# A change to a kernel

A Trainium2 kernel in Tile. Each change is traced through the code before it is run; then its result is given, and at the end why.

## The inputs

From the reference program:

~~~python
kernel_name = 'mk_seq_preln_d2_jaxref_r8_3889a9'
~~~

The reference program's inputs, by name, type and shape:

~~~text
L0_attn_x: float32 [4, 512, 256]
L0_attn_w_project: float32 [768, 256]
L0_attn_w_out: float32 [256, 256]
L0_ffn_router_w: float32 [2048, 256]
L0_ffn_router_b: float32 [2048]
L0_ffn_expert_w: float32 [8, 256, 256]
L0_ffn_expert_b: float32 [8, 256]
L1_attn_w_qkv: float32 [3072, 256]
L1_attn_w_proj: float32 [256, 2048]
L1_ffn_gate_W_packed: int32 [2048, 128]
L1_ffn_gate_scales: float32 [2048, 8]
L1_ffn_up_W_packed: int32 [2048, 128]
L1_ffn_up_scales: float32 [2048, 8]
L1_ffn_down_W_packed: int32 [256, 1024]
L1_ffn_down_scales: float32 [256, 64]
~~~

## The kernel

This version passes the check below. Parts that the changes do not touch are left out, as marked.

~~~python
from contextlib import ExitStack
import concourse.bass as bass
import concourse.tile as tile
from concourse import mybir
from concourse._compat import with_exitstack
from concourse.masks import make_identity
F32 = mybir.dt.float32
BF16 = mybir.dt.bfloat16
I32 = mybir.dt.int32
AF = mybir.ActivationFunctionType
ALU = mybir.AluOpType
AX = mybir.AxisListType
PSUM = bass.MemoryType.PSUM
P = 128
HID = 256
NS, NB = 4, 512
NT = 16
NC = 4
NBLK = 4
# ... lines 20 to 22 left out
NE = 8
NKV, HPK = 4, 4
SCALE1 = 1.0 / (128.0**0.5)
NJ = 8
@with_exitstack
def tile_transformer(
    ctx: ExitStack,
# ... lines 30 to 34 left out
    bias: bass.AP,
# ... lines 36 to 38 left out
    gate_w: bass.AP,
    gate_s: bass.AP,
    up_w: bass.AP,
    up_s: bass.AP,
    down_w: bass.AP,
    down_s: bass.AP,
    out: bass.AP,
):
    nc = tc.nc
    const = ctx.enter_context(tc.tile_pool(name="const", bufs=1))
    xres = const.tile([P, NT, HID], F32, name="xres")
    def load_x(j):
        nc.sync.dma_start(
            out=xres[:, 4 * j : 4 * j + 4, :], in_=x[:, 4 * j : 4 * j + 4, :]
        )
    for t, eng in ((0, nc.sync), (2, nc.scalar)):
        eng.dma_start(out=xres[:, t : t + 2, :], in_=x[:, t : t + 2, :])
    in_order = ctx.enter_context(ExitStack())
    order = {mybir.EngineType.PE, mybir.EngineType.DVE, mybir.EngineType.Pool}
    in_order.enter_context(tc.manual_schedule(engines=order))
    ident = const.tile([P, P], F32, name="ident")
    make_identity(nc, ident)
    eps_t = const.tile([P, 1], F32, name="eps_t")
    nc.vector.memset(eps_t, EPS)
    half_t = const.tile([P, 1], F32, name="half_t")
    nc.vector.memset(half_t, 0.5)
    mask32 = const.tile([P, 32], F32, name="mask32")
    nc.vector.tensor_reduce(
        mask32, ident.rearrange("p (t b) -> p b t", b=32), AX.X, ALU.add
    )
    fold8 = const.tile([P, 8], F32, name="fold8")
    nc.vector.tensor_reduce(
        fold8, ident.rearrange("p (t b) -> p b t", b=8), AX.X, ALU.add
    )
    mask8 = const.tile([P, NS, 8], F32, name="mask8")
    nc.vector.tensor_copy(mask8, fold8.unsqueeze(1).to_broadcast([P, NS, 8]))
    dn = ctx.enter_context(ExitStack())
    ps_dn = dn.enter_context(tc.tile_pool(name="dn", bufs=2, space=PSUM))
    w_ffn0 = ctx.enter_context(ExitStack())
    wa = w_ffn0.enter_context(tc.tile_pool(name="w_ffn0", bufs=1, side="right"))
    rw = wa.tile([P, 2, NE, HID], F32, name="rw")
    ew = wa.tile([P, 2, NE, HID], F32, name="ew")
    bp = wa.tile([P, 512], BF16, name="bp")
    sel = wa.tile([P, 8, P], BF16, name="sel")
    b1 = w_ffn0.enter_context(tc.tile_pool(name="f0_1", bufs=1, side="right"))
    b2 = w_ffn0.enter_context(tc.tile_pool(name="f0_2", bufs=2, side="right"))
    slot = 0
    def need(engine, cost, gap=0, cond=None):
        return engine, cost, gap, cond
    class Stream:
        def __init__(self, gen):
            self.gen, self.last = gen, slot
            self.next = next(gen, None)
        def ready(self, left):
            if self.next is None:
                return False
            engine, cost, gap, cond = self.next
            return left[engine] > 0 and slot >= self.last + gap and (cond is None or cond())
        def go(self):
            engine, cost = self.next[:2]
            self.last = slot
            self.next = next(self.gen, None)
            return engine, cost
    streams = []
    left = {"PE": 0.0, "DVE": 0.0}
    def fill(**budget):
        nonlocal slot
        slot += 1
        for engine, b in budget.items():
            left[engine] = min(left[engine], 0.0) + b
        again = True
        while again:
            again = False
            for stream in list(streams):
                while stream.ready(left):
                    engine, cost = stream.go()
                    left[engine] -= cost
                    again = True
                if stream.next is None:
                    streams.remove(stream)
    def rsqrt_guess(out, var, pool, n):
        v = pool.tile([P, 4], F32, tag="rs_v", name=f"rs_v{n}")
        i = pool.tile([P, 4], I32, tag="rs_i", name=f"rs_i{n}")
        nc.vector.tensor_scalar(v, var, EPS, None, ALU.add)
        nc.vector.tensor_scalar(i, v.bitcast(I32), 1, None, ALU.logical_shift_right)
        nc.vector.tensor_scalar(
            out.bitcast(I32), i, -1.0, float(0x5F3759DF), ALU.mult, ALU.add
        )
        return v
    def rsqrt_steps(eng, out, v, pool, n):
# ... lines 129 to 139 left out
        eng.tensor_tensor(out, out, u, ALU.mult)
    normed = []
    def norm_pieces(j, pool, small, out, deinterleave=False, eng=None, cond=None):
        yield need("DVE", 1.0, cond=lambda: not normed and (cond is None or cond()))
        normed.append(j)
        st = small.tile([P, 4, 6], F32, tag="ln_st", name=f"ln_st{j}")
        mv = small.tile([P, 4, 2], F32, tag="ln_mv", name=f"ln_mv{j}")
        rs = small.tile([P, 4], F32, tag="ln_rs", name=f"ln_rs{j}")
        for t in range(4):
            if t == 2:
                yield need("DVE", 1.0)
            nc.vector.bn_stats(st[:, t, :], xres[:, 4 * j + t, :])
            nc.vector.bn_aggr(mv[:, t, :], st[:, t, :])
        eng = eng or nc.gpsimd
        yield need("DVE", 0.6 if eng is nc.gpsimd else 2.6)
        v = rsqrt_guess(rs, mv[:, :, 1], small, j)
        rsqrt_steps(eng, rs, v, small, j)
        xn = pool.tile([P, 4, HID], F32, tag="xn", name=f"xn{j}")
        for t in range(4):
            if t % 2 == 0:
                yield need("DVE", 0.9, 2 if not t and eng is nc.gpsimd else 0)
            src, dst = xres[:, 4 * j + t, :], xn[:, t, :]
            if deinterleave:
                src = src.rearrange("p (k two) -> p two k", two=2)
                dst = dst.rearrange("p (two k) -> p two k", two=2)
            nc.vector.tensor_scalar(
                dst, src, mv[:, t, 0:1], rs[:, t : t + 1], ALU.subtract, ALU.mult
            )
        out.append(xn)
    def layernorm(j, pool, small, deinterleave=False):
        out = []
        for _ in norm_pieces(j, pool, small, out, deinterleave, nc.vector):
            pass
        normed.clear()
        return out[0]
    def transposed(xn, hc, ps_pool, tag, name):
        ps = ps_pool.tile([P, 4, P], F32, tag=tag, name=name)
        for t in range(4):
            nc.tensor.transpose(ps[:, t, :], xn[:, t, hc * P : (hc + 1) * P], ident)
        return ps
    def normed_T(j, pool, small, ps_pool, tag, deinterleave=False, out_pool=None):
        xn = layernorm(j, pool, small, deinterleave)
        xT = (out_pool or pool).tile([P, 2, 512], F32, tag="xT", name=f"xT{j}")
        for hc in range(2):
            ps = transposed(xn, hc, ps_pool, tag, f"xT_ps{j}_{hc}")
            nc.scalar.copy(xT[:, hc, :], ps.rearrange("p t q -> p (t q)"))
        return xT
    def add_residual(g, ps):
        nc.vector.tensor_tensor(xres[:, g, :], xres[:, g, :], ps, ALU.add)
    xTs = {}
    def dense(ps, g, w, pair, bias_at):
        nc.tensor.matmul(
            ps, lhsT=sel[:, bias_at + pair, :], rhs=bp, start=True, stop=False
        )
        xT = xTs[g // 4]
        for hc in range(2):
            nc.tensor.matmul(
                ps, lhsT=xT[:, hc, (g % 4) * P : (g % 4 + 1) * P],
                rhs=w[:, hc, 2 * pair : 2 * pair + 2, :].rearrange("p e o -> p (e o)"),
# ... lines 199 to 204 stand in the diff
        yield from norm_pieces(b, b1, b2, out, cond=lambda: b < 2 or done in halves)
        xT = b2.tile([P, 2, 512], F32, tag="xT", name=f"xT{b}")
        for hc in range(2):
            yield need("PE", 0.5, 1 - hc)
            ps = transposed(out[0], hc, ps_dn, "dn", f"xT_ps{b}_{hc}")
            nc.scalar.copy(xT[:, hc, :], ps.rearrange("p t q -> p (t q)"))
# ... lines 211 to 216 stand in the diff
                    "PE", 1.85,
                    cond=lambda g=g, at=(g - 0.9 + 0.22 * pair if g > 1 else 0.0):
                    g // 4 in xTs and (g < 2 or g - 2 in weights) and made() >= at,
                )
                if not pair:
# ... lines 222 to 232 stand in the diff
                    "PE", 1.85,
                    cond=lambda h=h, pair=pair: h in weights and weights[h][1] < slot
                    and (pair < 2 or (h, 0) in added) and (pair or not h or (h - 1, 1) in added)
                    and (made() >= h + 1 + 0.22 * pair or not logits),
                )
                c = weights[h][0]
                if pair % 2 == 0:
# ... lines 240 to 245 stand in the diff
                if pair % 2:
                    halves[h, pair // 2] = part, slot
    steps_made = 0
    def made():
        return steps_made / 17
    def counted(pieces):
        nonlocal steps_made
        for piece in pieces:
            yield piece
            steps_made += 1
    added = set()
    def addition_pieces():
        for g in range(NT):
            for half in range(2):
                yield need(
                    "DVE", 1.55,
                    cond=lambda k=(g, half): k in halves and halves[k][1] < slot,
                )
                part = halves[g, half][0]
                tt = nc.vector.tensor_tensor
                tt(part[:, 0:2], part[:, 0:2], part[:, 2:4], ALU.add)
                tt(part[:, 0], part[:, 0], part[:, 1], ALU.add)
                tt(xres[:, g, :], xres[:, g, :], part[:, 0], ALU.add)
                added.add((g, half))
    def weight_pieces():
        tt, stt = nc.vector.tensor_tensor, nc.vector.scalar_tensor_tensor
        for g in range(NT):
            yield need("DVE", 1.25, cond=lambda: g in logits and logits[g][1] < slot)
            d = logits[g][0]
            hi4 = b1.tile([P, 4, HID], F32, tag="hi4", name=f"hi4_{g}")
            lo4 = b1.tile([P, 4, HID], F32, tag="lo4", name=f"lo4_{g}")
            m2 = b1.tile([P, HID], F32, tag="m2", name=f"m2_{g}")
            gap = b1.tile([P, HID], F32, tag="gap", name=f"gap_{g}")
            th = b1.tile([P, HID], F32, tag="th", name=f"th_{g}")
            w1 = b1.tile([P, HID], F32, tag="w1", name=f"w1_{g}")
            c1 = b2.tile([P, NE], F32, tag="c1", name=f"c1_{g}")
            sums = b2.tile([P, NE + 1], F32, tag="sums", name=f"sums_{g}")
            tt(hi4, d[:, 0:4], d[:, 4:8], ALU.max)
            yield need("DVE", 1.25)
            tt(lo4, d[:, 0:4], d[:, 4:8], ALU.min)
            yield need("DVE", 1.4)
            lo2, hi2 = lo4[:, 0:2], lo4[:, 2:4]
            tt(lo2, lo2, lo4[:, 2:4], ALU.max)
            tt(hi2, hi4[:, 0:2], hi4[:, 2:4], ALU.max)
            yield need("DVE", 1.4)
            tt(hi4[:, 0:2], hi4[:, 0:2], hi4[:, 2:4], ALU.min)
            tt(lo2, lo2, hi4[:, 0:2], ALU.max)
            yield need("DVE", 1.7)
            tt(gap, hi2[:, 0], hi2[:, 1], ALU.min)
            tt(m2, lo2[:, 0], lo2[:, 1], ALU.max)
            tt(m2, m2, gap, ALU.max)
            tt(gap, hi2[:, 0], hi2[:, 1], ALU.max)
            tt(gap, gap, m2, ALU.subtract)
            nc.scalar.activation(th, gap, AF.Tanh, scale=0.5)
            nc.scalar.activation(w1, th, AF.Identity, bias=half_t, scale=0.5)
            for e in (0, 4):
                yield need("DVE", 1.25)
                tt(
                    d[:, e : e + 4], d[:, e : e + 4],
                    m2.unsqueeze(1).to_broadcast([P, 4, HID]), ALU.subtract,
                )
            yield need("DVE", 0.7, 1)
            owing = b2.tile([P, HID], F32, tag="owing", name=f"owing_{g}_")
            nc.vector.tensor_scalar(gap, gap, 0.0, -1.0, ALU.is_equal, ALU.mult)
            stt(owing, th, -1.0, gap, ALU.add, ALU.add)
            nc.vector.memset(sums[:, NE : NE + 1], 0.0)
            for e in range(NE):
                spare = b2.tile([P, HID], BF16, tag="spare", name=f"spare_{g}_{e}")
                nc.scalar.activation(
                    spare, owing, AF.Relu, scale=-1.0, accum_out=sums[:, e : e + 1]
                )
                yield need("DVE", 0.95)
                junk = b2.tile([P, HID], BF16, tag="junk", name=f"junk_{g}_{e}")
                stt(junk, d[:, e], 0.0, w1, ALU.is_gt, ALU.mult, accum_out=c1[:, e : e + 1])
                if e < NE - 1:
                    less = b2.tile([P, HID], F32, tag="owing", name=f"owing_{g}_{e}")
                    stt(less, d[:, e], 0.0, owing, ALU.is_equal, ALU.add)
                    owing = less
            yield need("DVE", 0.3, 1)
            tt(sums[:, :NE], sums[:, :NE], sums[:, 1:], ALU.subtract)
            stt(c1, sums[:, :NE], 0.5, c1, ALU.mult, ALU.add)
            weights[g] = c1, slot
            del logits[g]
    with ExitStack() as l0:
        w0 = l0.enter_context(tc.tile_pool(name="w_l0", bufs=1))
        a1 = l0.enter_context(tc.tile_pool(name="l0_1", bufs=1))
        a2 = l0.enter_context(tc.tile_pool(name="l0_2", bufs=2))
        a3 = l0.enter_context(tc.tile_pool(name="l0_3", bufs=3))
        ps_sc = l0.enter_context(tc.tile_pool(name="l0_sc", bufs=5, space=PSUM))
        ps_mm = l0.enter_context(tc.tile_pool(name="l0_mm", bufs=1, space=PSUM))
        wp = w0.tile([P, 2, 768], F32, name="wp")
# ... lines 337 to 348 stand in the diff
                to = va.shape[1] if j == NBLK - 1 else (j + 1) * per_block
                nc.gpsimd.memset(va[:, j * per_block : to], 1.0)
                nc.gpsimd.memset(keys[96:97], 1.0)
            elif i:
                nc.gpsimd.memset(keys[32 * i - 32 : 32 * i - 31], 1.0)
            else:
                nc.gpsimd.memset(keys, 0.0)
        nc.vector.memset(va[:, :per_block], 1.0)
        nc.gpsimd.tensor_copy(
            qk[:, :, 0].rearrange("p g s q -> p g (s q)"),
            shift_row.unsqueeze(1).to_broadcast([P, 4, 512]),
        )
        nc.gpsimd.memset(qk[:, :, NBLK].rearrange("p g s q -> p g (s q)"), 0.0)
        ident_h = w0.tile([P, P], BF16, name="ident_h")
        nc.gpsimd.tensor_copy(ident_h, ident)
        later = w0.tile([P, P], BF16, name="later")
        nc.gpsimd.memset(later, 0.0)
        nc.gpsimd.affine_select(
            out=later, in_=later, compare_op=ALU.is_ge, fill=NEG,
            base=0, pattern=[[-1, P]], channel_multiplier=1,
        )
        bs = a3.tile([P, 512], F32, tag="pt", name="bs")
        nc.vector.memset(bs, 0.0)
        for i in range(3):
            nc.sync.dma_start(out=bs[32 * i : 32 * i + 8, :], in_=bias)
        def blanks(xn):
# ... lines 375 to 378 left out
            nc.gpsimd.memset(qk[:, :, NBLK + 1].rearrange("p g s q -> p g (s q)"), 0.0)
# ... lines 380 to 386 left out
            nc.gpsimd.tensor_tensor(br, bs, bh, ALU.subtract)
            nc.gpsimd.tensor_copy(bh, br)
            nc.gpsimd.tensor_copy(bp[32:64], bh[32:64])
            nc.gpsimd.tensor_tensor(br, br, bh, ALU.subtract)
            nc.gpsimd.tensor_copy(bp[64:96], br[64:96])
            for i in range(8):
                nc.gpsimd.tensor_copy(sel[:, i, :], mask32[:, i : i + 1].to_broadcast([P, P]))
        def load_pair(w, dram, n):
            hc, e = divmod(n, 4)
            tc.keep_in_program_order(
                nc.sync.dma_start(
                    out=w[:, hc, 2 * e : 2 * e + 2],
                    in_=dram[hc * P : (hc + 1) * P, 2 * e : 2 * e + 2],
                )
            )
        def project(j, xT, half, stage, i):
            at = 256 * (1 - i) + 128 * half
            ps = ps_dn.tile([P, 512], F32, tag="dn", name=f"qk_ps{j}_{half}_{i}")
            for hc in range(2):
                nc.tensor.matmul(
                    ps, lhsT=wp[:, hc, at : at + P],
# ... lines 408 to 410 left out
            if i:
                to = 4 + j % 2
# ... lines 413 to 421 left out
        def values(j, xT, s):
            ps = ps_dn.tile([P, 2, HID], F32, tag="dn", name=f"v_ps{j}_{s}")
# ... lines 424 to 429 left out
            at = j * per_block
            to = va[:, at : at + per_block].rearrange("p (s h d) -> p s h d", s=NS, d=17)
# ... lines 432 to 434 left out
        def prepare(j):
# ... lines 436 to 439 left out
            xT = a1.tile([P, 2, NS, P], F32, tag="xT0", name=f"xT0_{j}")
# ... lines 441 to 471 left out
        NBT = len(batches)
# ... lines 473 to 478 left out
            tiles = [ps_sc.tile([P, 512], F32, tag="sc", name=f"s1_{n}_{h}") for h in range(4)]
# ... lines 480 to 488 left out
        def mask(n):
# ... lines 490 to 492 left out
            for ps in tiles:
                for b in range(nb):
                    to = b * nk + j * P
# ... lines 496 to 506 left out
            ps = ps_mm.tile([P, 4, P], F32, tag="mm", name=f"mxT_{n}")
# ... lines 508 to 515 left out
        def powers(n):
            j, s, gs = batches[n]
            nk, nb = (j + 1) * P, len(gs)
            tiles = [ps_sc.tile([P, 512], F32, tag="sc", name=f"s2_{n}_{h}") for h in range(4)]
            for b, g in enumerate(gs):
                for c in range(j + 1):
                    at = b * nk + c * P
# ... lines 523 to 530 left out
            for pair in range(2):
# ... lines 532 to 536 left out
                last = pt[:, :, : nb * nk].rearrange("p h (b k) -> p h b k", b=nb)[
# ... lines 538 to 540 left out
                if nb == 1:
                    last, pattern = last[:, :, 0], [[0, 2], [1, P]]
# ... lines 543 to 548 left out
        def mixed(n):
            j, s, gs = batches[n]
            nb = len(gs)
            av = ps_dn.tile([P, 4, P], F32, tag="dn", name=f"av_{n}")
            for b, g in enumerate(gs):
                for c in range(j + 1):
                    for r in range(4):
                        at = c * per_block + (s * NH0 + 4 * g + r) * 17
# ... lines 557 to 567 left out
        def divided(j, s):
            yield need("PE", 0.5, 1)
            avs = avs_of.pop((j, s))
            ps = ps_dn.tile([P, NH0, 32], F32, tag="dn", name=f"av_T{j}_{s}")
# ... lines 572 to 585 left out
            ps = ps_dn.tile([P, 2, P], F32, tag="dn", name=f"oq_T{j}_{s}")
# ... lines 587 to 593 left out
            for t in (0, 2):
                yield need("PE", 1.75, 1)
                ps = ps_dn.tile([P, 2, HID], F32, tag="dn", name=f"o0_{j}_{t}")
                for i in range(2):
                    for k in range(2):
                        nc.tensor.matmul(
# ... lines 600 to 603 left out
                            rhs=wo[:, k, :], start=k == 0, stop=k == 1,
                        )
                yield need("DVE", 0.7, 1)
                both = xres[:, 4 * j + t : 4 * j + t + 2, :]
                nc.vector.tensor_tensor(both, both, ps, ALU.add)
            streams.insert(len(streams) - experts_from, Stream(hidden_pieces(j)))
        ps = ps_mm.tile([P, 4, P], F32, tag="mm", name="idle")
# ... lines 611 to 616 left out
        for piece in prepare(0):
            pass
        nc.sync.dma_start(out=wo, in_=w_out.rearrange("(k p) o -> p k o", p=P))
        greatest(0)
        mask(0)
        streams += [
            Stream(addition_pieces()), Stream(counted(weight_pieces())), Stream(result_pieces()),
            Stream(logit_pieces()),
        ]
        experts_from = 4
        for n in range(NBT):
            j, s, gs = batches[n]
            if (not n or batches[n - 1][0] != j) and j + 1 < NBLK:
                inputs = Stream(prepare(j + 1))
                streams.insert(0, inputs)
            if n + 1 < NBT and batches[n + 1][0] != j:
                while inputs.next is not None:
                    fill(PE=2.0, DVE=2.0)
            with tc.high_priority(offset=AHEAD):
                if n + 1 < NBT:
                    greatest(n + 1)
                shift(n)
                if n + 1 < NBT:
                    mask(n + 1)
            fill(PE=(4.0, 2.0, 1.8, 1.6)[j], DVE=2.6)
            with tc.high_priority(offset=AHEAD):
                if n:
                    mixed(n - 1)
                powers(n)
            if n and batches[n - 1][2][-1] == 3:
                streams.insert(0, Stream(divided(*batches[n - 1][:2])))
            fill(PE=(4.0, 2.4, 2.2, 2.0)[j], DVE=2.6)
            if n < 8:
                w, dram = (rw, router_w) if n < 4 else (ew, expert_w)
                load_pair(w, dram, 2 * n % 8)
                load_pair(w, dram, 2 * n % 8 + 1)
            if 1 <= n < 11:
                blank(2 + (n - 1) // 5, (n - 1) % 5)
            if n in (2, 6):
                load_x(n // 4 + 2)
        mixed(NBT - 1)
        last = Stream(divided(*batches[NBT - 1][:2]))
# ... lines 659 to 701 stand in the diff
        for hc in range(2):
            nc.sync.dma_start(out=wqkv[:, hc], in_=w_qkv[hc * P : (hc + 1) * P])
        wpj = wb.tile([P, NKV * HPK, HID], F32, name="wpj")
# ... lines 705 to 719 stand in the diff
                        start=hc == 0, stop=hc == 1,
# ... lines 721 to 740 stand in the diff
                    nc.tensor.matmul(
# ... lines 742 to 790 stand in the diff
                    r = slice(32 * c, 32 * c + 32)
# ... lines 792 to 875 stand in the diff
                    th = d3.tile([P, 512], F32, tag="th", name=f"th_{n}")
                    nc.scalar.activation(sq, gp, AF.Square)
                    nc.vector.tensor_scalar(sq, sq, 0.044715, 1.0, ALU.mult, ALU.add)
                    nc.vector.tensor_tensor(sq, sq, gp, ALU.mult)
                    nc.scalar.activation(th, sq, AF.Tanh, scale=0.7978845608028654)
                    nc.vector.scalar_tensor_tensor(th, th, 1.0, gp, ALU.add, ALU.mult)
# ... lines 882 to 887 stand in the diff
                ps = ps_o.tile([P, HID], F32, tag="o", name=f"y_{j}_{t}")
                for c in range(2 * NJ):
                    nc.tensor.matmul(
                        ps, lhsT=it[:, c // 2, c % 2, t * P : (t + 1) * P],
                        rhs=wd[:, c // 2, c % 2, :], start=c == 0, stop=c == 2 * NJ - 1,
                    )
                add_residual(4 * j + t, ps)
            nc.sync.dma_start(
                out=out[:, 4 * j : 4 * j + 4, :], in_=xres[:, 4 * j : 4 * j + 4, :]
            )
        pending = None
        for j in range(NBLK):
            it = inner(j)
            if pending is not None:
                down(*pending)
            pending = (j, it)
        down(*pending)
def kernel(**inputs):
    import numpy as np
    import concourse.bacc as bacc
    from concourse.bass_utils import run_bass_kernel_spmd
    a = {k: np.asarray(v) for k, v in inputs.items()}
    def inner_units(m):
        m = m.reshape(*m.shape[:-1], NJ, P, 2)
        return np.swapaxes(m, -1, -2)
    laid = {
        "x": a["L0_attn_x"].reshape(NS, NT, NC, 8, HID).transpose(2, 0, 3, 1, 4)
        .reshape(P, NT, HID),
        "w_project": a["L0_attn_w_project"].T,
        "w_out": a["L0_attn_w_out"].T,
        "router_w": a["L0_ffn_router_w"].reshape(HID, NE, HID).transpose(2, 1, 0),
        "bias": np.concatenate(
            [
                a["L0_ffn_router_b"].reshape(HID, NE).T.reshape(4, 512),
# ... lines 922 to 925 left out
        "w_qkv": a["L1_attn_w_qkv"].T.reshape(HID, NKV, HPK + 2, P),
        "w_proj": a["L1_attn_w_proj"].T,
        "gate_w": inner_units(a["L1_ffn_gate_W_packed"].T),
        "gate_s": inner_units(a["L1_ffn_gate_scales"].T).reshape(8, 2048),
        "up_w": inner_units(a["L1_ffn_up_W_packed"].T),
        "up_s": inner_units(a["L1_ffn_up_scales"].T).reshape(8, 2048),
        "down_w": a["L1_ffn_down_W_packed"].T.reshape(NJ, P, HID),
        "down_s": a["L1_ffn_down_scales"].T.reshape(NJ, 8, HID),
# ... lines 934 to 936 left out
    for name, m in laid.items():
        m = np.ascontiguousarray(m)
        arrays[f"in_{name}"] = m
        args.append(
            nc.dram_tensor(
                f"in_{name}", m.shape, mybir.dt.from_np(m.dtype), kind="ExternalInput"
            ).ap()
        )
    args.append(nc.dram_tensor("out_0", (P, NT, HID), F32, kind="ExternalOutput").ap())
# ... lines 946 to 950 left out
~~~

## The check

Each version is built for the chip and then run in the instruction-level simulator with its race detector on. The run must end, and the outputs must be finite and agree with the reference within bounds. A version can fail by a data race, a semaphore race, a deadlock, NaN or inf, wrong values, a read of memory that it has not written, or a refusal by the build. The simulator fills memory that was never written with NaN and refuses most reads of bytes that still belong to an earlier tile. Tile gives a tile its slot at its first write; tiles of one tag take their slots in the order in which the code first writes them, while other ready work may be reordered; a deadlock over slots is found when the kernel is built. The race detector takes semaphore waits and drains, with what follows from them, as order. Queue order serves between TensorE's matmuls and transposes, except in the row-tile case below; on another engine it does not order a compute instruction's write after an earlier compute instruction's read, whatever the distance. It also counts as data races, when nothing orders them, two engines on one PSUM bank and 32-partition quadrant, reads included; two matmuls from different row tiles of one tiling mode into one bank and quadrant; and two Pool instructions in which different Q7 cores both read or both write the same 16 partitions, the cores being counted from each operand's start partition. A wait on an engine's compute instruction covers its earlier compute instructions. Most reads of SBUF or PSUM bytes last written under another tensor's name are refused, padding included.

## Change 1, to the kernel above

~~~diff
--- before.py
+++ after.py
@@ -199,6 +199,7 @@
                 start=False, stop=hc == 1,
             )
     logits, weights, halves = {}, {}, {}
+    products_left = 8 * NT
     def hidden_pieces(b):
         out = []
         done = (4 * b - 5, 1)
@@ -211,6 +212,7 @@
         normed.clear()
         xTs[b] = xT
     def logit_pieces():
+        nonlocal products_left
         for g in range(NT):
             for pair in range(4):
                 yield need(
@@ -222,11 +224,13 @@
                     lg = b2.tile([P, NE, HID], F32, tag="lg", name=f"lg{g}")
                 ps = ps_dn.tile([P, 512], F32, tag="dn", name=f"lg_ps{g}_{pair}")
                 dense(ps, g, rw, pair, 0)
+                products_left -= 1
                 nc.scalar.copy(
                     lg[:, 2 * pair : 2 * pair + 2, :].rearrange("p e o -> p (e o)"), ps
                 )
             logits[g] = lg, slot
     def result_pieces():
+        nonlocal products_left
         for h in range(NT):
             for pair in range(4):
                 yield need(
@@ -240,6 +244,7 @@
                     part = b1.tile([P, 4, HID], F32, tag="part", name=f"part{h}_{pair}")
                 ps = ps_dn.tile([P, 2, HID], F32, tag="dn", name=f"eo{h}_{pair}")
                 dense(ps.rearrange("p e o -> p (e o)"), h, ew, pair, 4)
+                products_left -= 1
                 for i in range(2):
                     e = 2 * pair + i
                     nc.scalar.mul(part[:, e % 4], ps[:, i], c[:, e : e + 1])
@@ -337,12 +342,12 @@
         for hc in range(2):
             eng = nc.sync if hc else nc.scalar
             eng.dma_start(out=wp[:, hc, :], in_=w_project[hc * P : (hc + 1) * P, :])
-        wo = w0.tile([P, 2, HID], F32, name="wo")
         shift_row = mask32[:, 0:1]
         qk = w0.tile([P, 4, NBLK + 2, NS, P], F32, name="qk")
         maxes = [w0.tile([P, 4, 4, 32], F32, name=f"mx{i}") for i in range(2)]
         va = w0.tile([P, NBLK * NS * NH0 * 17 + 15], F32, name="va")
         per_block = NS * NH0 * 17
+        wo = w0.tile([P, 2, HID], F32, name="wo")
         def blank(j, i):
             keys = qk[:, :, j].rearrange("p g s q -> p g (s q)")
             if i == 4:
@@ -659,43 +664,37 @@
         streams.insert(0, last)
         while last.next is not None:
             fill(PE=2.0, DVE=2.6)
-        in_order.close()
-    def dequant(pool, n, packed, scales, low, high):
-        shape = list(low.shape)
-        wi = pool.tile(shape, I32, tag="dq_w", name=f"dq_w{n}")
-        sc = pool.tile(shape, F32, tag="dq_s", name=f"dq_s{n}")
-        nc.sync.dma_start(out=wi, in_=packed)
-        for b in range(8):
-            nc.sync.dma_start(out=sc[16 * b : 16 * b + 16], in_=scales(b))
-        for half, dst in enumerate((low, high)):
-            mi = pool.tile(shape, I32, tag="dq_m", name=f"dq_m{n}_{half}")
-            si = pool.tile(shape, I32, tag="dq_i", name=f"dq_i{n}_{half}")
-            a = pool.tile(shape, F32, tag="dq_a", name=f"dq_a{n}_{half}")
-            b_ = pool.tile(shape, F32, tag="dq_b", name=f"dq_b{n}_{half}")
-            if half:
-                nc.vector.tensor_scalar(
-                    mi, wi, 4, 7, ALU.logical_shift_right, ALU.bitwise_and
-                )
-                nc.vector.tensor_scalar(
-                    si, wi, 4, 8, ALU.logical_shift_right, ALU.bitwise_and
-                )
-            else:
-                nc.vector.tensor_scalar(mi, wi, 7, None, ALU.bitwise_and)
-                nc.vector.tensor_scalar(si, wi, 8, None, ALU.bitwise_and)
-            nc.vector.scalar_tensor_tensor(a, mi, 4.0, mi, ALU.max, ALU.add)
-            nc.vector.tensor_scalar(b_, mi, 6.0, 2.0, ALU.max, ALU.mult)
-            nc.vector.scalar_tensor_tensor(a, a, -16.0, b_, ALU.add, ALU.add)
-            nc.vector.tensor_scalar(b_, si, -0.125, 0.5, ALU.mult, ALU.add)
-            nc.vector.tensor_tensor(a, a, b_, ALU.mult)
-            nc.vector.tensor_tensor(dst, a, sc, ALU.mult)
-    def dequant_in(pool, name, w, s, dst, q):
-        dequant(
-            pool, f"{name}{q}",
-            w[:, q].rearrange("p a k -> p (a k)"),
-            lambda b: s[b : b + 1, q * 256 : (q + 1) * 256].to_broadcast([16, 256]),
-            dst[:, 0, q].rearrange("p a k -> p (a k)"),
-            dst[:, 1, q].rearrange("p a k -> p (a k)"),
+    def dequant_pieces(pool, once, n, packed, scales, to):
+        wi = pool.tile([P, 2, HID], I32, tag="dq_w", name=f"dq_w{n}")
+        sc = pool.tile([P, 2, HID], F32, tag="dq_s", name=f"dq_s{n}")
+        for i in range(2):
+            nc.sync.dma_start(out=wi[:, i], in_=packed[i])
+            for b in range(8):
+                nc.sync.dma_start(out=sc[16 * b : 16 * b + 16, i], in_=scales[i](b))
+        mi = once.tile([P, 2, 2, HID], I32, tag="dq_m", name=f"dq_m{n}")
+        si = once.tile([P, 2, 2, HID], I32, tag="dq_i", name=f"dq_i{n}")
+        a = once.tile([P, 2, 2, HID], F32, tag="dq_a", name=f"dq_a{n}")
+        over = once.tile([P, 2, 2, HID], F32, tag="dq_b", name=f"dq_b{n}")
+        sign = once.tile([P, 2, 2, HID], F32, tag="dq_c", name=f"dq_c{n}")
+        ts, stt, tt = (
+            nc.vector.tensor_scalar, nc.vector.scalar_tensor_tensor, nc.vector.tensor_tensor
         )
+        yield need("DVE", 0.9)
+        ts(mi[:, :, 0], wi, 7, None, ALU.bitwise_and)
+        ts(mi[:, :, 1], wi, 4, 7, ALU.logical_shift_right, ALU.bitwise_and)
+        nc.scalar.activation(over, mi, AF.Relu, bias=minus_12, scale=2.0)
+        yield need("DVE", 0.9)
+        ts(si[:, :, 0], wi, 8, None, ALU.bitwise_and)
+        ts(si[:, :, 1], wi, 4, 8, ALU.logical_shift_right, ALU.bitwise_and)
+        nc.scalar.activation(sign, si, AF.Identity, bias=half_t, scale=-0.125)
+        yield need("DVE", 1.25)
+        stt(a, mi, 4.0, mi, ALU.max, ALU.add)
+        yield need("DVE", 1.25)
+        stt(a, a, -4.0, over, ALU.add, ALU.add)
+        yield need("DVE", 1.25)
+        tt(a, a, sign, ALU.mult)
+        yield need("DVE", 1.3)
+        tt(to, a, sc.unsqueeze(2).to_broadcast([P, 2, 2, HID]), ALU.mult)
     with ExitStack() as l1:
         wb = l1.enter_context(tc.tile_pool(name="w_l1", bufs=1))
         wqkv = wb.tile([P, 2, NKV, HPK + 2, P], F32, name="wqkv")
@@ -705,15 +704,27 @@
         nc.sync.dma_start(out=wpj, in_=w_proj.rearrange("(e p) h -> p e h", p=P))
         c1 = l1.enter_context(tc.tile_pool(name="l1_1", bufs=1))
         c2 = l1.enter_context(tc.tile_pool(name="l1_2", bufs=2))
-        ps_mm = l1.enter_context(tc.tile_pool(name="l1_mm", bufs=4, space=PSUM))
+        ps_a = l1.enter_context(tc.tile_pool(name="l1_a", bufs=4, space=PSUM))
         ps_y = l1.enter_context(tc.tile_pool(name="l1_y", bufs=1, space=PSUM))
         seen = mask8.rearrange("p s b -> p (s b)").unsqueeze(1).to_broadcast([P, 16, 32])
+        minus_12 = wb.tile([P, 1], F32, name="minus_12")
+        nc.gpsimd.memset(minus_12, -12.0)
         state = {}
-        def start_block(j):
-            xT = normed_T(j, c1, c1, ps_mm, "mm")
-            v = c1.tile([P, 4, NKV, P], F32, tag="v", name=f"v{j}")
+        def into_T(out, to, name):
+            for hc in range(2):
+                yield need("PE", 0.5, 1 - hc)
+                ps = transposed(out[0], hc, ps_dn, "dn", f"{name}_ps{hc}")
+                nc.scalar.copy(to[:, hc, :], ps.rearrange("p t q -> p (t q)"))
+            normed.clear()
+        def start_pieces(j):
+            out = []
+            yield from norm_pieces(j, c1, c1, out, cond=lambda: (4 * j + 3, 1) in added)
+            xT = c2.tile([P, 2, 512], F32, tag="xT", name=f"xT1_{j}")
+            yield from into_T(out, xT, f"xT1_{j}")
+            v = c2.tile([P, 4, NKV, P], F32, tag="v", name=f"v{j}")
             for t in range(4):
-                ps = ps_mm.tile([P, 512], F32, tag="mm", name=f"v1_ps{j}_{t}")
+                yield need("PE", 1.75, 0 if t else 1)
+                ps = ps_dn.tile([P, 512], F32, tag="dn", name=f"v1_ps{j}_{t}")
                 for hc in range(2):
                     nc.tensor.matmul(
                         ps, lhsT=xT[:, hc, t * P : (t + 1) * P], rhs=wqkv[:, hc, :, HPK + 1, :],
@@ -721,20 +732,24 @@
                     )
                 nc.scalar.copy(v[:, t].rearrange("p k d -> p (k d)"), ps)
             state[j] = xT, v, []
-        def probs(j, kv):
-            xT, _, _ = state[j]
-            n = f"{j}_{kv}"
-            qT = c1.tile([P, HPK, 512], F32, tag="qT", name=f"qT{n}")
-            kT = c1.tile([P, 512], F32, tag="kT", name=f"kT1_{n}")
-            for h in range(HPK + 1):
-                ps = ps_mm.tile([P, 512], F32, tag="mm", name=f"qk1_ps{n}_{h}")
-                for hc in range(2):
-                    nc.tensor.matmul(
-                        ps, lhsT=wqkv[:, hc, kv, h, :], rhs=xT[:, hc, :],
-                        start=hc == 0, stop=hc == 1,
-                    )
-                nc.scalar.copy(kT if h == HPK else qT[:, h, :], ps)
-            ps = ps_mm.tile([P, 4, HPK, 32], F32, tag="mm", name=f"s_{n}")
+        def project1(p, h):
+            j, kv = divmod(p, NKV)
+            xT = state[j][0]
+            if not h:
+                qT = c1.tile([P, HPK, 512], F32, tag="qT", name=f"qT{p}")
+                kT = c1.tile([P, 512], F32, tag="kT", name=f"kT1_{p}")
+                state["qk"] = qT, kT
+            qT, kT = state["qk"]
+            ps = ps_dn.tile([P, 512], F32, tag="dn", name=f"qk1_ps{p}_{h}")
+            for hc in range(2):
+                nc.tensor.matmul(
+                    ps, lhsT=wqkv[:, hc, kv, h, :], rhs=xT[:, hc, :],
+                    start=hc == 0, stop=hc == 1,
+                )
+            nc.scalar.copy(kT if h == HPK else qT[:, h, :], ps)
+        def score(p):
+            qT, kT = state.pop("qk")
+            ps = ps_dn.tile([P, 4, HPK, 32], F32, tag="dn", name=f"s1_{p}")
             for t in range(4):
                 for c in range(NC):
                     at = t * P + 32 * c
@@ -742,49 +757,50 @@
                         ps[32 * c : 32 * c + 32, t], lhsT=kT[:, at : at + 32],
                         rhs=qT[:, :, at : at + 32], start=True, stop=True,
                     )
-            sm = c1.tile([P, 16, 32], F32, tag="sm", name=f"sm{n}")
+            state["s"] = ps
+        def softmax_1(p):
+            ps = state.pop("s")
+            sm = c1.tile([P, 16, 32], F32, tag="sm", name=f"sm{p}")
             nc.vector.transpose(
                 sm.rearrange("p i k -> p (i k)"), ps.rearrange("p t h q -> p (t h q)")
             )
             nc.vector.tensor_tensor(sm, sm, seen, ALU.mult)
-            sc = c2.tile([P, 16, 4], F32, tag="sc", name=f"sc{n}")
+            sc = c1.tile([P, 16, 4], F32, tag="sc", name=f"sc{p}")
             nc.vector.tensor_reduce(
                 sc.rearrange("p i s -> p (i s)"),
                 sm.rearrange("p i (s b) -> p (i s) b", b=8), AX.X, ALU.add,
             )
-            mx = c2.tile([P, 16], F32, tag="mx", name=f"mx1_{n}")
-            sub = c2.tile([P, 16, 4], F32, tag="sub", name=f"sub{n}")
-            ex = c2.tile([P, 16, 4], F32, tag="ex", name=f"ex{n}")
-            pr = c2.tile([P, 16, 4], F32, tag="pr", name=f"pr{n}")
+            mx = c1.tile([P, 16], F32, tag="mx", name=f"mx1_{p}")
+            ex = c1.tile([P, 16, 4], F32, tag="ex", name=f"ex{p}")
             nc.vector.tensor_reduce(mx, sc, AX.X, ALU.max)
             nc.vector.tensor_tensor(
-                sub, sc, mx.unsqueeze(2).to_broadcast([P, 16, 4]), ALU.subtract
-            )
-            nc.scalar.activation(ex, sub, AF.Exp, scale=SCALE1)
+                sc, sc, mx.unsqueeze(2).to_broadcast([P, 16, 4]), ALU.subtract
+            )
+            nc.scalar.activation(ex, sc, AF.Exp, scale=SCALE1)
+            state["ex"] = ex, mx
+        def softmax_2(p):
+            ex, mx = state.pop("ex")
             nc.vector.tensor_reduce(mx, ex, AX.X, ALU.add)
             nc.vector.reciprocal(mx, mx)
             nc.vector.tensor_tensor(
-                pr, ex, mx.unsqueeze(2).to_broadcast([P, 16, 4]), ALU.mult
-            )
-            return pr
-        def mix(j, kv, pr):
-            _, v, ys = state[j]
-            if not kv:
-                for i in range(2):
-                    ys.append(ps_y.tile([P, 2, HID], F32, tag=f"y{i}", name=f"o1_{j}_{i}"))
-            n = f"{j}_{kv}"
-            full = c1.tile([P, 16, NS, 8], F32, tag="full", name=f"full{n}")
+                ex, ex, mx.unsqueeze(2).to_broadcast([P, 16, 4]), ALU.mult
+            )
+            full = c1.tile([P, 16, NS, 8], F32, tag="full", name=f"full{p}")
             nc.vector.tensor_tensor(
                 full.rearrange("p i s b -> p (i s) b"),
-                pr.rearrange("p i s -> p (i s)").unsqueeze(2).to_broadcast([P, 64, 8]),
+                ex.rearrange("p i s -> p (i s)").unsqueeze(2).to_broadcast([P, 64, 8]),
                 fold8.unsqueeze(1).to_broadcast([P, 64, 8]), ALU.mult,
             )
-            pT = c1.tile([P, 4, HPK, 32], F32, tag="pT", name=f"pT{n}")
+            pT = c1.tile([P, 4, HPK, 32], F32, tag="pT", name=f"pT{p}")
             nc.vector.transpose(
                 pT.rearrange("p t h q -> p (t h q)"), full.rearrange("p i s b -> p (i s b)")
             )
+            state["p"] = pT
+        def mix(p):
+            j, kv = divmod(p, NKV)
+            v, pT = state[j][1], state.pop("p")
             avs = [
-                ps_mm.tile([P, 4, HPK, 32], F32, tag="mm", name=f"a_{n}_{c}") for c in range(NC)
+                ps_a.tile([P, 4, HPK, 32], F32, tag="a", name=f"a_{p}_{c}") for c in range(NC)
             ]
             for t in range(4):
                 for c in range(NC):
@@ -792,84 +808,119 @@
                     nc.tensor.matmul(
                         avs[c][:, t], lhsT=v[r, t, kv, :], rhs=pT[r, t], start=True, stop=True
                     )
-            oT = c2.tile([P, HPK, 512], F32, tag="oT", name=f"oT{n}")
+            oT = c2.tile([P, HPK, 512], F32, tag="oT", name=f"oT{p}")
             oq = oT.rearrange("p h (t c q) -> p c t h q", c=NC, q=32)
             for c in range(NC):
                 nc.scalar.copy(oq[:, c], avs[c])
+            state["o"] = oT
+        def output(p, t):
+            j, kv = divmod(p, NKV)
+            ys = state[j][2]
+            if not kv and t % 2 == 0:
+                ys.append(ps_y.tile([P, 2, HID], F32, tag=f"y{t // 2}", name=f"o1_{j}_{t}"))
             last = kv == NKV - 1
+            for h in range(HPK):
+                nc.tensor.matmul(
+                    ys[t // 2][:, t % 2], lhsT=state["o"][:, h, t * P : (t + 1) * P],
+                    rhs=wpj[:, HPK * kv + h, :],
+                    start=kv == 0 and h == 0 and t % 2 == 0,
+                    stop=last and h == HPK - 1 and t % 2 == 1,
+                )
+        def residuals(j):
+            for i in range(2):
+                both = xres[:, 4 * j + 2 * i : 4 * j + 2 * i + 2, :]
+                nc.vector.tensor_tensor(both, both, state[j][2][i], ALU.add)
+        def first_pieces(xT):
+            out = []
+            yield from norm_pieces(0, c1, c1, out, deinterleave=True)
+            yield from into_T(out, xT, "xT2_0")
+        def weight_in_pieces(dq, dq1):
+            for q in range(NJ):
+                yield from dequant_pieces(
+                    dq, dq1, f"gu{q}",
+                    [w[:, q].rearrange("p a k -> p (a k)") for w in (gate_w, up_w)],
+                    [
+                        lambda b, s=s: s[b : b + 1, q * 256 : (q + 1) * 256].to_broadcast([16, 256])
+                        for s in (gate_s, up_s)
+                    ],
+                    wgu[:, :, :, q],
+                )
+        NP = NBLK * NKV
+        inputs = Stream(start_pieces(0))
+        streams.insert(0, inputs)
+        while inputs.next is not None:
+            fill(PE=2.0, DVE=3.0)
+        share = 0.0
+        def between(dve=None):
+            fill(PE=1.9 * share + 0.2, DVE=dve or 2.7 * share + 1.2)
+        for p in range(-1, NP):
+            j, kv = divmod(p, NKV)
+            if p == 2 * NKV - 1:
+                while (NT - 1, 1) not in added:
+                    fill(PE=2.0, DVE=3.0)
+                w_ffn0.close()
+                wc = ctx.enter_context(tc.tile_pool(name="w_ffn1", bufs=1, side="right"))
+                wgu = wc.tile([P, 2, 2, NJ, 2 * P], F32, name="wgu")
+                x_first = wc.tile([P, 2, 512], F32, name="x_first")
+                dq = l1.enter_context(tc.tile_pool(name="l1_dq", bufs=2))
+                dq1 = l1.enter_context(tc.tile_pool(name="l1_dq1", bufs=1))
+                streams += [Stream(first_pieces(x_first)), Stream(weight_in_pieces(dq, dq1))]
+            share = products_left / (9 * (2 * NKV - 1 - p)) if p < 2 * NKV - 1 else 0.0
+            new = p + 1 < NP
+            if p % NKV == 0 and j + 1 < NBLK:
+                inputs = Stream(start_pieces(j + 1))
+                streams.insert(0, inputs)
+            if new and (p + 1) % NKV == 0:
+                while inputs.next is not None:
+                    fill(PE=2.0, DVE=3.0)
+            for h in range(HPK + 1):
+                if h == 2 and p >= 0:
+                    mix(p)
+                if new:
+                    project1(p + 1, h)
+                    between()
             for t in range(4):
-                for h in range(HPK):
-                    nc.tensor.matmul(
-                        ys[t // 2][:, t % 2], lhsT=oT[:, h, t * P : (t + 1) * P],
-                        rhs=wpj[:, HPK * kv + h, :],
-                        start=kv == 0 and h == 0 and t % 2 == 0,
-                        stop=last and h == HPK - 1 and t % 2 == 1,
-                    )
-                if last and t % 2:
-                    both = xres[:, 4 * j + t - 1 : 4 * j + t + 1, :]
-                    nc.vector.tensor_tensor(both, both, ys[t // 2], ALU.add)
-        FILLS = 9
-        pending = None
-        def attention_part(j, kv):
-            nonlocal pending
-            if kv == 0:
-                if pending is not None:
-                    mix(*pending)
-                    pending = None
-                start_block(j)
-            pr = probs(j, kv)
-            if pending is not None:
-                mix(*pending)
-            pending = (j, kv, pr)
-        for j in range(2):
-            while (4 * j + 3, 1) not in added:
-                fill(PE=2.0, DVE=3.0)
-            for kv in range(NKV):
-                attention_part(j, kv)
-                for _ in range(FILLS):
-                    fill(PE=2.0, DVE=3.0)
+                if p >= 0:
+                    output(p, t)
+                if not t and new:
+                    between()
+                    score(p + 1)
+                elif t == 1 and new:
+                    softmax_1(p + 1)
+                    between(1.2)
+                elif t == 2 and new:
+                    softmax_2(p + 1)
+                    between()
+                else:
+                    between()
+            if p >= 0 and kv == NKV - 1:
+                residuals(j)
         while streams:
             fill(PE=2.0, DVE=3.0)
-        w_ffn0.close()
-        wc = ctx.enter_context(tc.tile_pool(name="w_ffn1", bufs=1, side="right"))
-        wg = wc.tile([P, 2, NJ, 2, P], F32, name="wg")
-        wu = wc.tile([P, 2, NJ, 2, P], F32, name="wu")
-        dq = l1.enter_context(tc.tile_pool(name="l1_dq", bufs=2))
-        for j in range(2, NBLK):
-            for kv in range(NKV):
-                with tc.high_priority(offset=150):
-                    attention_part(j, kv)
-                q = NKV * (j - 2) + kv
-                dequant_in(dq, "g", gate_w, gate_s, wg, q)
-                dequant_in(dq, "u", up_w, up_s, wu, q)
-        mix(*pending)
+        in_order.close()
     dn.close()
     with ExitStack() as f1:
         wd_p = f1.enter_context(tc.tile_pool(name="f1_w", bufs=1))
         d2 = f1.enter_context(tc.tile_pool(name="f1_2", bufs=2))
+        d1 = f1.enter_context(tc.tile_pool(name="f1_1", bufs=1))
         d3 = f1.enter_context(tc.tile_pool(name="f1_3", bufs=3))
         ps_gu = f1.enter_context(tc.tile_pool(name="f1_gu", bufs=2, space=PSUM))
         ps_x = f1.enter_context(tc.tile_pool(name="f1_x", bufs=2, space=PSUM))
         ps_o = f1.enter_context(tc.tile_pool(name="f1_o", bufs=2, space=PSUM))
         wd = wd_p.tile([P, NJ, 2, HID], F32, name="wd")
         def inner(j):
-            xT = normed_T(j, d2, d2, ps_x, "x", deinterleave=True)
+            xT = normed_T(j, d2, d2, ps_x, "x", deinterleave=True) if j else x_first
             it = d2.tile([P, NJ, 2, 512], F32, tag="it", name=f"it{j}")
             for jj in range(NJ):
-                if j == 0:
-                    dequant(
-                        d2, f"d{jj}", down_w[jj],
-                        lambda b: down_s[jj, b : b + 1, :].to_broadcast([16, HID]),
-                        wd[:, jj, 0], wd[:, jj, 1],
-                    )
                 for par in range(2):
                     n = f"{j}_{jj}_{par}"
                     gp = ps_gu.tile([P, 512], F32, tag="g", name=f"g_{n}")
                     up = ps_gu.tile([P, 512], F32, tag="u", name=f"u_{n}")
-                    for w, ps in ((wg, gp), (wu, up)):
+                    for w, ps in ((0, gp), (1, up)):
                         for half in range(2):
                             nc.tensor.matmul(
-                                ps, lhsT=w[:, half, jj, par, :], rhs=xT[:, half, :],
+                                ps, lhsT=wgu[:, w, half, jj, par * P : (par + 1) * P],
+                                rhs=xT[:, half, :],
                                 start=half == 0, stop=half == 1,
                             )
                     sq = d3.tile([P, 512], F32, tag="sq", name=f"sq_{n}")
@@ -882,6 +933,17 @@
                     nc.vector.scalar_tensor_tensor(
                         it[:, jj, par, :], th, 0.5, up, ALU.mult, ALU.mult
                     )
+                if j < 2 and jj % 4 == 3:
+                    at = 4 * j + 2 * (jj // 4)
+                    for _ in dequant_pieces(
+                        d2, d1, f"d{at}", [down_w[at + i] for i in range(2)],
+                        [
+                            lambda b, i=i: down_s[at + i, b : b + 1, :].to_broadcast([16, HID])
+                            for i in range(2)
+                        ],
+                        wd[:, at : at + 2],
+                    ):
+                        pass
             return it
         def down(j, it):
             for t in range(4):
~~~

### Trace

**Step 1. The hunks.**
- Counter `products_left = 8 * NT` = 128, decremented in `logit_pieces` and `result_pieces`. Python only.
- `wo` is declared later in `w0`; only addresses in `w0` can move.
- `dequant` becomes `dequant_pieces`: tags `dq_w`, `dq_s` in `pool`; `dq_m`, `dq_i`, `dq_a`, `dq_b`, `dq_c` in `once`. `minus_12` and `half_t` are biases.
- `in_order.close()` moves to the end of l1.
- l1: `ps_mm` becomes `ps_a` (tag `a`, 4 banks), other products go to tag `dn`; `minus_12` is in `wb`; `v` and `xT` are in `c2`.
- Attention is split into `project1`, `score`, `softmax_1`, `softmax_2`, `mix`, `output`, `residuals`.
- Loop `p` runs from -1 to 15; `w_ffn0` closes at p = 7; `wgu`, `x_first`, `dq`, `dq1` open there.
- f1: `d1` is added, block 0 reads `x_first`, matmuls read `wgu`, and down weights are dequantised after `jj` 3 and 7 of blocks 0 and 1.

**Step 2. Counter.** 16 groups × 4 pairs × 2 streams = 128. `share` divides by 9·(7 - p): 72 at p = -1, 9 at p = 6. At p = 7 the guard gives 0.0, so there is no division by zero. Closed.

**Step 3. `wo`.** Its only printed write is the DMA after `prepare(0)`. It keeps its name, and its writer and reader do not change. Closed.

**Step 4. SBUF in l1.** Small tiles are rounded to 32 bytes, allowing 64 for the omitted scratch.
- `const`: 16384 + 512 + 32 + 32 + 128 + 32 + 128 = 17248.
- Right side: `wa` 35840; `b1` 5·4096 = 20480; `b2` 2·14720 = 29440. Together 85760.
- `wb`: 24576 + 16384 + 32 = 40992.
- `c1`: 288 + 4096 + 8192 + 2048 + 2048 + 256 + 64 + 256 + 2048 + 2048 = 21344.
- `c2`: 2·(4096 + 8192 + 8192) = 40960.

The sum is 206304, against about 208 KiB. After `w_ffn0.close()`: 17248 + 103296 + 36864 (`wc`) + 8192 (`dq`) + 20480 (`dq1`) = 186080. It fits.

**Step 5. SBUF in f1.** 17248 + 36864 + `wd` 16384 + `d2` 2·45344 = 90688 + `d1` 20480 + `d3` 12288 = 193952. It fits.

**Step 6. PSUM.** l1: dn 2 + a 4 + y0, y1 = 8 banks. f1: g, u 4 + x 2 + o 2 = 8. Both fit.

**Step 7. The loop over p.**
- p = -1: `divmod(-1, 4)` = (-1, 3), `inputs` is already drained, and `project1(0, 0..4)`, `score(0)`, `softmax_1(0)`, `softmax_2(0)` run. `mix` and `output` are guarded by `p >= 0`.
- p = 3: `inputs` for block 1 is drained, `mix(3)` falls at h = 2, then the outputs and `residuals(0)`.
- p = 7: the loop on `(NT - 1, 1) not in added` ends once all expert streams are done. Only then is the right side reused.
- p = 15: `new` is false, and outputs and `residuals(3)` finish.

Can the `normed` lock stall? Both `hidden_pieces` and `into_T` clear it after the transposes, and `start_pieces(2)` needs only (11, 1), which the expert streams reach by themselves. No stall.

**Step 8. Single-slot tiles.** `pT` of p is read by `mix(p)` at h = 2, before `softmax_2(p + 1)` writes the next at t = 2. `qT` and `kT` of p + 1 are read by `score(p + 1)` before `project1(p + 2, 0)`. `v` of j + 1 is written from p = 4j on, while `v` of j - 1 was last read by `mix(4j - 1)`. Two slots hold this. Closed.

**Step 9. PSUM groups.** Does interleaving break `ys`? `start` is set only at kv = 0, h = 0, even t, clearing the bank's bits. Odd t then overwrites where bits are clear, as the Trainium skill's PSUM page states for matmuls without the first flag. No other matmul enters that bank between them. In `mix`, the four row tiles c write four different `avs[c]` banks. In `score`, c selects a column tile, which may share a bank. Closed.

**Step 10. Dequantisation arithmetic.** Old: max(m,4) + m - 16 + 2·max(m,6). New: max(m,4) + m - 4 + relu(2m - 12), and relu(2m - 12) = 2·max(m,6) - 12. These are equal. The sign is 0.5 - 0.125·s in both. `wgu[:, :, :, q]` is [P,2,2,256] in order (gate/up, half, unit), which the matmul's `wgu[:, w, half, jj, par * P ...]` matches. `wd[:, at : at + 2]` gets at = 0, 2 in block 0 and 4, 6 in block 1, before `down(0)`. Values close.

**Step 11. `x_first`.** `first_pieces` starts at p = 7, after `residuals(0)` at p = 3, and `while streams` drains it before l1 closes. It lives in `wc`, opened on `ctx`, so it is alive in f1. Closed.

**Step 12. The biases.** `half_t` is in `const`. `minus_12` is `wb.tile([P, 1], F32, name="minus_12")`, and `wb = l1.enter_context(...)`. Does its life cover every read? In l1, `weight_in_pieces` reads it legally. In f1, `inner` runs `dequant_pieces(d2, d1, ...)`, which issues
`nc.scalar.activation(over, mi, AF.Relu, bias=minus_12, scale=2.0)`
after `with ExitStack() as l1` has ended. Four such activations (at = 0, 2, 4, 6) read a tile of a closed pool.

**Step 13. What stands on those bytes.** `minus_12` sits near 17248 + 40960 = 58208. In f1 `wd` takes 17248 to 33632 and `d2` 33632 to 124320, so `d2` covers it. Nothing writes -12 again in f1.

**Step 14. How it is met.** Tile's release of a tile depends on all accessors of it. So `minus_12`, and with it `wb`, is released only after the f1 activations. Those need `mi`, which comes from `wi` in `d2`, and `d2` stands on `wb`'s range. If the space passes on as a pool, the chain closes: `d2` waits for `wb`, `wb` for the activation, the activation for `mi`, `mi` for `wi` in `d2`. The build finds that cycle. If release were placed at the pool's end regardless of later reads, the activation could instead read bytes of a `d2` tile and the simulator would refuse it. The printed code does not settle the builder's choice, but all-accessor release favours the cycle.

**Step 15. Weighing.** Arithmetic, banks, space and slot rotation close. The one fault is the use of `minus_12` beyond the life of `wb`, present on every schedule. The forecast is a deadlock over space found at build, with a refused stale read as the second candidate.

Verdict before the run: it deadlocks (chance of passing: 5 in 100).

### Result

The version deadlocked.

~~~text
DeadlockException: Deadlock detected!
Tile u_0_1_0_8236 (needed by I-8239, InstMatmult from kernel.py::921) is waiting for a slot of tag 'u' of pool 'f1_gu' (bufs=2); all of that tag's slots are held by u_0_0_0_8208, u_0_0_1_8222.
Tile th_0_1_1_8256 (needed by I-8260, InstActivation from kernel.py::931) is waiting for a slot of tag 'th' of pool 'f1_3' (bufs=3); all of that tag's slots are held by th_0_0_0_8214, th_0_0_1_8228, th_0_1_0_8242.
Tile g_0_2_1_8277 (needed by I-8279, InstMatmult from kernel.py::921) is waiting for a slot of tag 'g' of pool 'f1_gu' (bufs=2); all of that tag's slots are held by g_0_1_1_8249, g_0_2_0_8263.
If the tiles on a line above must be live at the same time, raise bufs= for their tag or give some of them another tag.
  line 1008, in kernel: with tile.TileContext(nc) as tc:
~~~

## Trying a fix

Steps 12 to 14 found this fault. `u_0_0_0` and `th_0_0_0` keep their slots because their reader's output `it` lies in `d2`, held back by `wb`; the waits of `u_0_1_0`, `th_0_1_1` and `g_0_2_1` follow. `minus_12` needs a pool that outlives l1: `wc`.

~~~diff
--- before.py
+++ after.py
@@ -708,6 +708,4 @@
         ps_y = l1.enter_context(tc.tile_pool(name="l1_y", bufs=1, space=PSUM))
         seen = mask8.rearrange("p s b -> p (s b)").unsqueeze(1).to_broadcast([P, 16, 32])
-        minus_12 = wb.tile([P, 1], F32, name="minus_12")
-        nc.gpsimd.memset(minus_12, -12.0)
         state = {}
         def into_T(out, to, name):
@@ -863,4 +861,6 @@
                 wgu = wc.tile([P, 2, 2, NJ, 2 * P], F32, name="wgu")
                 x_first = wc.tile([P, 2, 512], F32, name="x_first")
+                minus_12 = wc.tile([P, 1], F32, name="minus_12")
+                nc.gpsimd.memset(minus_12, -12.0)
                 dq = l1.enter_context(tc.tile_pool(name="l1_dq", bufs=2))
                 dq1 = l1.enter_context(tc.tile_pool(name="l1_dq1", bufs=1))
~~~

`wc` is opened on `ctx` before the dequantisation streams start, so every read of `minus_12` falls within its life and `wb` can be released before f1. By the trace's totals the 32 bytes bring l1 after the close to 186080 and f1 to 193984, while l0 gains nothing. The in-order Pool memset waits only for earlier work on the `w_ffn0` bytes. A second fault hidden by the deadlock remains possible, but none is visible in the printed code. Chance of passing: 86 in 100.

The patched version passed the check.

The pass bears out that `wb` was held by `minus_12`; the message names the waiting tiles and the slot holders, but the link from them through `it` and `d2` to `wb` rests on the code, and the version was not run on a chip. The patch cures the fault and gives up no part of the change: the tile and its memset move to p = 7, before the first read. `const`, beside `half_t`, would also outlive the reads, at 32 bytes more during l0.

## Why change 1 failed

A tile's release depends on all its accessors, so a read after its pool has closed still holds back the space that later pools take over. The rule comes from Tile's release by accessors together with the code's pool scopes. Before the change the old `dequant`, also called from `inner`, took its constants only as immediates such as `6.0, 2.0`, so no tile of l1 was read in f1. Raising `bufs` would leave the cycle (not run).

On a chip. The build stops while the instructions are being ordered, so no program exists and nothing reaches a chip.

The trace in hindsight. The forecast was right, and by the real cause. Steps 12 and 14 decided it, and they hold. The totals 206304, 186080 and 193952 recount, as do the divisors 72 and 9, the 8 banks in each phase, and 58208 inside 33632 to 124320.

Step 14 closed its cycle through `wi`. The message lists waits at earlier instructions of `inner`; by the code they go back to the products that write into `it` in the same pool. Step 14 left open how closed pools hand over space, with a refused stale read as the alternative; the result settles that in favour of the cycle.

To carry over. Check that the pool of a tile outlives the last read of the tile, above all where a helper reads it by closure and is also called from a later phase. A tile of a closed pool read later can hold back the space that the read itself depends on.
